# A change to a kernel

A Trainium2 kernel in raw Bass. Each change is traced through the code before it is run; then its result is given, and at the end why.

## The inputs

The reference program's inputs, by name, type and shape:

~~~text
x: float32 [6250, 256]
src: int32 [100000]
dst: int32 [100000]
edge_attr_64: float32 [100000, 64]
edge_type_6: int32 [100000]
edge_weight: float32 [100000]
node_type_3: int32 [6250]
L0_gnn_ln_g: float32 [256]
L0_gnn_ln_b: float32 [256]
L0_gnn_Wq: float32 [256, 256]
L0_gnn_bq: float32 [256]
L0_gnn_Wk: float32 [256, 256]
L0_gnn_bk: float32 [256]
L0_gnn_Wv: float32 [256, 256]
L0_gnn_bv: float32 [256]
L0_gnn_Wo: float32 [256, 256]
L0_gnn_bo: float32 [256]
L0_gnn_Wdk: float32 [256, 64]
L0_gnn_bdk: float32 [256]
L0_gnn_Wdv: float32 [256, 64]
L0_gnn_bdv: float32 [256]
L1_gnn_Wk: float32 [3, 256, 256]
L1_gnn_bk: float32 [3, 256]
L1_gnn_Wq: float32 [3, 256, 256]
L1_gnn_bq: float32 [3, 256]
L1_gnn_Wv: float32 [3, 256, 256]
L1_gnn_bv: float32 [3, 256]
L1_gnn_Wa: float32 [3, 256, 256]
L1_gnn_ba: float32 [3, 256]
L1_gnn_rel_pri: float32 [6, 4]
L1_gnn_rel_att: float32 [6, 4, 64, 64]
L1_gnn_rel_msg: float32 [6, 4, 64, 64]
L1_gnn_skip: float32 [3]
L1_gnn_ln_g: float32 [3, 256]
L1_gnn_ln_b: float32 [3, 256]
~~~

## The kernel

This version passes the check below. Parts that the changes do not touch are left out, as marked.

~~~python
from contextlib import ExitStack
import numpy as np
import concourse.bass as bass
from concourse import mybir
F32 = mybir.dt.float32
F32R = mybir.dt.float32r
BF16 = mybir.dt.bfloat16
I32 = mybir.dt.int32
ALU = mybir.AluOpType
ACT = mybir.ActivationFunctionType
AX = mybir.AxisListType.X
ds = bass.ds
P = 128
N, E, D, R = 6250, 100000, 256, 64
TYPES, RELS, HEADS = 3, 6, 4
DK = D // HEADS
HALF = D // P
EPS = 1e-5
CUTOFF = 5.0
SUB = 21
SEG = SUB * RELS
GROUP = 124
GROUPS = -(-N // GROUP)
SUBS = -(-N // SUB)
BATCHES_0 = -(-N // P)
NP = BATCHES_0 * P
MINI = 4
# ... lines 28 to 33 stand in the diff
U, U1 = 8, 6
BIG = 2.0 ** 100
# ... lines 36 to 39 left out
RANGE_ROWS, SUB_COLS, RANGE_COLS = 100, 3, 4
RANGES = RANGE_ROWS * RANGE_COLS
# ... lines 42 to 47 stand in the diff
    def __init__(self, i, off, unroll):
        self.i, self.off, self.unroll = i, off, unroll
    def slot(self, depth):
        return self.off % depth
    def prev(self, n=1):
        return Item(self.i, self.off - n, self.unroll)
# ... lines 54 to 62 left out
def wait(eng, sem, item, lag=0, per=1, extra=0):
    value = item.count(lag, per, extra)
    if not (isinstance(value, int) and value <= 0):
        eng.wait_ge(sem, value)
# ... lines 67 to 69 left out
def wait_slot(eng, sems, item, dmas=1):
    eng.wait_ge(sems[item.slot(item.unroll)], item.round() * (16 * dmas))
def wait_pair(eng, sems, item):
    eng.wait_ge(sems[item.slot(2)], item.i * (8 * item.unroll) + 16 * (item.off // 2))
# ... lines 74 to 90 left out
def run_chunks(eng, steps, stages, unroll):
    most = max(lag for lag, _ in stages)
    for s in range(2 * unroll):
        for lag, f in stages:
            if s >= lag:
                f(Item(s // unroll, s % unroll - lag, unroll))
    with eng.Fori(2, steps) as i:
        for u in range(unroll):
            for lag, f in stages:
                f(Item(i, u - lag, unroll))
    for e in range(most):
        for lag, f in stages:
            if e < lag:
                f(Item(steps, e - lag, unroll))
def halves(ap):
    return ap.rearrange("(c p) n -> p c n", p=P)
def build(nc, x, rec, edge_feat_t, node_type, w0, out):
    with ExitStack() as top:
        def sem(name):
            return nc.alloc_semaphore(name=name)
        def sems(name, n):
            return [sem(f"{name}{k}") for k in range(n)]
        def keep(name, shape, dt=F32):
# ... lines 114 to 121 stand in the diff
        agg_xh_d = dram("agg0_and_x_plus_h", [GROUPS * GROUP + P, 2 * D])
        who_d = dram("nodes_by_type", [BATCHES * P, 2], I32)
        x1h1_d = dram("x1_and_h1", [BATCHES * P, 2 * D])
        kv1_d = dram("kv1_table", [NP, 2 * D])
        qrel_d = dram("q_by_relation", [NP * RELS, D])
        acc_d = dram("acc1_table", [SUBS * SEG + P, HEADS * (DK + 1)])
# ... lines 128 to 135 stand in the diff
        before = nc.snapshot_sems()
        prepare(nc, c)
# ... lines 138 to 142 left out
        c.update(w1=w1, w1_loaded=w1_loaded)
# ... lines 144 to 150 left out
        c.update(w2=w2, w2_loaded=w2_loaded)
        edges_1(nc, c)
        nodes_out(nc, c)
def prepare(nc, c):
    sem = c["sem"]
    w0 = c["w0"]
    ROW = PER_PART // MINI
    with ExitStack() as ctx:
# ... lines 159 to 166 stand in the diff
        span = sb("span", [REAL_PARTS, 2, ROW])
        inner = sb("inner", [REAL_PARTS, 2, ROW])
        order = sb("order", [REAL_PARTS, 2, REAL_PARTS])
        ends = sb("ends", [P, 2, REAL_PARTS])
# ... lines 171 to 180 left out
        row = sb("row", [1, 2, RANGES])
        lo_f, hi_f, len_f = row[:, 0, :], sb("hi_f", [1, RANGES]), sb("len_f", [1, RANGES])
        of_subs = slice(0, SUBS)
# ... lines 184 to 208 left out
        loaded, consts_loaded = sem("prep_loaded"), sem("prep_consts")
# ... lines 210 to 214 left out
        rec_ready, stored = sem("rec_ready"), sem("prep_stored")
        range_ready, range_turned = sem("range_ready"), sem("range_turned")
        kinds_loaded, so_far_ready, counts_summed = sem("kinds_loaded"), sem("so_far_ready"), sem("type_counts_summed")
        in_batch_ready, in_lane_ready, who_summed = sem("in_batch_ready"), sem("in_lane_ready"), sem("who_summed")
# ... lines 219 to 224 stand in the diff
                sp.dma_start(rec_in[:], c["rec"].rearrange("(p t) f -> p t f", p=P)).then_inc(loaded, 16)
                sp.dma_start(kind_in[:], c["node_type"].rearrange("o (p j) -> (o p) j", p=P)
                             ).then_inc(kinds_loaded, 16)
                sp.dma_start(ahead[:], w0["ahead"]).then_inc(kinds_loaded, 16)
                sp.dma_start(lane[:], w0["lane"].to_broadcast([P, P])).then_inc(kinds_loaded, 16)
                sp.dma_start(node_id[:], w0["node_id"]).then_inc(kinds_loaded, 16)
                sp.dma_start(c["ident"][:], w0["ident"]).then_inc(consts_loaded, 16)
                sp.dma_start(order[:], w0["order"]).then_inc(consts_loaded, 16)
# ... lines 233 to 244 stand in the diff
                sp.wait_ge(stored, 48)
            @block.gpsimd
# ... lines 247 to 255 left out
            def _(act):
                act.wait_ge(clipped, 1)
                act.wait_ge(filled, 1)
                act.activation(cosine[:], clip[:], ACT.Sin, bias=half_pi[:],
                               scale=-float(np.pi) / CUTOFF).then_inc(cosine_ready, 1)
# ... lines 261 to 287 left out
            def _(dve):
                links = [0]
                def link(ins):
                    ins.then_inc(link_sem, 1)
                    links[0] += 1
                    dve.wait_ge(link_sem, links[0])
                dve.memset(half_pi[:], float(np.pi) / 2).then_inc(filled, 1)
# ... lines 295 to 301 stand in the diff
                dve.wait_ge(kinds_loaded, 80)
                for t in range(TYPES):
                    link(dve.tensor_scalar(of_type[:, t, :], kind_in[:], float(t), None, ALU.is_equal))
# ... lines 305 to 325 left out
                link(dve.tensor_copy(spot_i[:], spot_f[:]))
                link(dve.tensor_scalar(batch_i[:], spot_i[:], P.bit_length() - 1, None, ALU.arith_shift_right))
# ... lines 328 to 334 stand in the diff
                link(dve.tensor_reduce(span[:, 1, ::-1], minis, AX, ALU.min))
                dve.tensor_tensor_scan(inner[:, 0, :], span[:, 0, :], span[:, 0, :], -1.0,
# ... lines 337 to 340 left out
                dve.tensor_scalar(clip[:], clip[:], CUTOFF, None, ALU.min).then_inc(clipped, 1)
# ... lines 342 to 360 left out
                link(dve.tensor_scalar(edge_range[:, 1, :], full[:, 1, :], -1.0, float(2 * REAL_PARTS - 1),
                                       ALU.mult, ALU.add))
                dve.tensor_scalar(row_of[:, 1, :], edge_range[:, 1, :], float(REAL_PARTS), None,
# ... lines 364 to 374 stand in the diff
                def lanes(ap, m):
                    return ap.rearrange("p (o n) -> p o n", o=1).to_broadcast([P, m, ap.shape[1]])
                dve.tensor_tensor(in_batch[:], lanes(lane[0:P, 0:BATCHES], BATCHES_0), spread(batch_f[:], BATCHES),
                                  ALU.is_equal).then_inc(in_batch_ready, 1)
                dve.wait_ge(in_batch_ready, 1)
                dve.tensor_tensor(in_batch[:], in_batch[:], spread(node_id[:], BATCHES), ALU.mult).then_inc(in_batch_ready, 1)
                for j in range(0, BATCHES_0, LANE_STEP):
                    some = slice(j, j + LANE_STEP)
                    dve.tensor_tensor(in_lane[:, some], lanes(lane[0:P, :], LANE_STEP), spread(lane_f[:, some], P),
                                      ALU.is_equal).then_inc(in_lane_ready, 1)
# ... lines 385 to 390 left out
                dve.tensor_scalar(edge_range[:], partial[:], float(MINIS), None, ALU.min).then_inc(range_ready, 1)
# ... lines 392 to 394 left out
                dve.tensor_scalar(who[:, :, 1], who_p[:], float(NOBODY), None, ALU.add).then_inc(who_ready, 1)
                dve.wait_ge(range_turned, 1)
                dve.tensor_copy(row[:, 0, :], row_p[0][:])
                dve.tensor_copy(row[:, 1, :], row_p[1][:]).then_inc(range_ready, 1)
                dve.wait_ge(range_ready, 2)
# ... lines 400 to 405 stand in the diff
                link(dve.tensor_scalar(a0, len_f[:, of_groups], float(m0 - 1), None, ALU.add))
                link(dve.tensor_scalar(a0, a0, m0.bit_length() - 1, None, ALU.arith_shift_right))
# ... lines 408 to 422 left out
def nodes_0(nc, c):
    sem, sems = c["sem"], c["sems"]
    w0 = c["w0"]
    UN = 4
    with ExitStack() as ctx:
        def sb(name, shape, dt=F32):
            return ctx.enter_context(nc.sbuf_tensor(name, shape, dt))
        def ps(name, shape):
            return ctx.enter_context(nc.psum_tensor(name, shape, F32))
# ... lines 432 to 443 left out
        kv = [sb(f"kv0{k}", [P, 2 * D]) for k in range(4)]
# ... lines 445 to 464 left out
        held, tail_stored = sem("node0_held"), sem("q0_tail_stored")
# ... lines 466 to 644 left out
def edges_0(nc, c):
    sem, sems = c["sem"], c["sems"]
    w0 = c["w0"]
    with ExitStack() as ctx:
        def sb(name, shape, dt=F32):
            return ctx.enter_context(nc.sbuf_tensor(name, shape, dt))
        def ps(name, shape, dt=F32):
            return ctx.enter_context(nc.psum_tensor(name, shape, dt))
        PAIR = T0 // 2
        AHEAD = 4
        TILE_ORDER = tuple(h * PAIR + t for t in range(PAIR) for h in range(2))
        BIAS_REST = 32
        w_raw, b_raw = sb("w_edge_raw", [P, 2 * D]), sb("b_edge_raw", [P, 2 * D])
        w_lead, w_rest = sb("w_edge_lead", [P, 2 * D], F32R), sb("w_edge_rest", [P, 2 * D], F32R)
# ... lines 659 to 665 stand in the diff
        q_blk = [sb(f"q_blk{k}", [P, Q_ROW]) for k in range(U)]
        keep = [sb(f"keep{k}", [GROUP, 1]) for k in range(U)]
        kv = [sb(f"kv{k}", [P, T0, 2 * D]) for k in range(AHEAD)]
        hot = [sb(f"hot{k}", [P, T0, GROUP], BF16) for k in range(4)]
        hot_w = [sb(f"hot_weighted{k}", [P, T0, GROUP]) for k in range(2)]
        hotT = [sb(f"hotT{k}", [GROUP, T0, P], F32R) for k in range(2)]
        gates = [sb(f"gates{k}", [P, T0, 2 * D]) for k in range(2)]
        attn = [sb(f"attn{k}", [P, T0]) for k in range(2)]
        attn_act = [sb(f"attn_act{k}", [P, T0]) for k in range(2)]
        weight = [sb(f"weight{k}", [P, T0]) for k in range(2)]
# ... lines 676 to 685 left out
        loaded, gathered = sems("edge0_loaded", U), sems("kv0_gathered", U)
        keep_ready, hot_ready, hot_w_ready = sem("keep_ready"), sem("hot_ready"), sem("hot_weighted")
        hotT_turned, hotT_ready = sem("hotT_turned"), sem("hotT_ready")
        gates_summed, gates_ready = sem("gates_summed"), sem("gates_ready")
        qe_ready, qk_ready, attn_ready = sem("qe_ready"), sem("qk_ready"), sem("attn_ready")
        attn_act_ready, weight_ready = sem("attn_act_ready"), sem("weight_ready")
        msg_ready, msg_summed, total_ready = sem("msg_ready"), sem("msg_summed"), sem("total_ready")
        stored, held, iota_ready = sem("total_stored"), sem("edge0_held"), sem("iota_0_ready")
        LOADS = 3
        def first_of(s):
            return q_blk[s][:, 2 * D:Q_ROW]
        with nc.Block() as block:
            @block.sync
            def _(sp):
                sp.wait_ge(filled, 1)
                for h in range(2):
                    sp.dma_start(w_raw[h * R:(h + 1) * R, :], w0["w_edge"]).then_inc(w_loaded, 16)
                    for row in (h * R, h * R + BIAS_REST):
                        sp.dma_start(b_raw[row:row + 1, :], w0["b_edge"]).then_inc(w_loaded, 16)
                steps = chunk_steps(sp, c["steps0"])
                blk, k_in, first, n, at, quad, row, done = (
# ... lines 707 to 710 left out
                def load(it):
# ... lines 712 to 717 left out
                    edge = sp.snap(at, min_val=0, max_val=EP - CH0)
# ... lines 719 to 756 left out
            def _(pool):
                steps = chunk_steps(pool, c["steps0"])
# ... lines 759 to 773 left out
            def _(act):
                steps = chunk_steps(act, c["steps0"])
# ... lines 776 to 780 left out
                def hot_out(it):
                    k = it.slot(2)
                    wait(act, hotT_turned, it)
                    wait(act, qe_ready, it, 2)
                    act.copy(hotT[k][:], hotT_p[:]).then_inc(hotT_ready, 1)
# ... lines 786 to 812 left out
            def _(dve):
# ... lines 814 to 819 left out
                dve.tensor_copy(ident16[:], c["ident"][:])
                dve.tensor_scalar(iota_0[:], c["iota"][:, 0:GROUP], c["lane_col"][:], None, ALU.subtract).then_inc(iota_ready, 1)
# ... lines 822 to 827 left out
                for h in range(2):
                    row = slice(h * R + BIAS_REST, h * R + BIAS_REST + 1)
                    dve.tensor_tensor(b_rows[row, :], b_raw[row, :], b_lead[row, :], ALU.subtract).then_inc(w_ready, 1)
                dve.wait_ge(iota_ready, 1)
                steps = chunk_steps(dve, c["steps0"])
                def one_hot(it):
                    s = it.slot(U)
                    wait_slot(dve, loaded, it, LOADS)
                    wait(dve, hot_w_ready, it, 4)
                    dve.scalar_tensor_tensor(hot[it.slot(4)][:],
                                             iota_0[:].rearrange("p (o n) -> p o n", o=1).to_broadcast([P, T0, GROUP]),
                                             first_of(s), rec[s][:, :, 1:2].to_broadcast([P, T0, GROUP]),
                                             ALU.add, ALU.is_equal).then_inc(hot_ready, 1)
                def same_block(it):
                    s = it.slot(U)
                    last = s if isinstance(it.i, int) and it.index == 0 else it.prev().slot(U)
                    wait(dve, total_ready, it, U)
                    dve.tensor_tensor(keep[s][:], first_of(s)[0:GROUP], first_of(last)[0:GROUP],
                                      ALU.is_equal).then_inc(keep_ready, 1)
                def q_times_k(it):
                    wait(dve, qe_ready, it)
                    wait_slot(dve, gathered, it, T0)
                    dve.tensor_tensor(qe_p[:], qe_p[:], kv[it.slot(AHEAD)][:, :, 0:D], ALU.mult).then_inc(qk_ready, 1)
                def split_rest(it):
                    k, s = it.slot(2), it.slot(U)
                    wait(dve, lead_ready, it)
                    wait(dve, gates_summed, it, 2, per=T0)
                    dve.tensor_tensor(rest[k][:], feat[s][:], lead[k][:], ALU.subtract).then_inc(rest_ready, 1)
                def scores(it):
                    k = it.slot(2)
                    wait(dve, gates_ready, it, per=T0)
# ... lines 859 to 865 left out
                def add_total(it):
# ... lines 867 to 869 left out
                    wait(dve, stored, it, U, per=16)
                    wait(dve, total_ready, it, 1)
                    dve.scalar_tensor_tensor(total[s][0:GROUP], total[it.prev().slot(U)][0:GROUP], keep[s][:],
                                             sum_p[:, k, :], ALU.mult, ALU.add).then_inc(total_ready, 1)
                def weights(it):
# ... lines 875 to 881 stand in the diff
                    dve.sem_inc(held, 1)
                    wait_slot(dve, gathered, it, T0)
                    dve.sem_inc(held, 1)
                    wait(dve, gates_ready, it, per=T0)
                    dve.sem_inc(held, 1)
                    dve.tensor_tensor(msg[k][:], kv[it.slot(AHEAD)][:, :, D:2 * D], gates[k][:, :, D:2 * D],
                                      ALU.mult).then_inc(msg_ready, 1)
# ... lines 889 to 891 left out
            def _(pe):
                pe.wait_ge(w_ready, 3)
                steps = chunk_steps(pe, c["steps0"])
                def turn(it):
                    wait(pe, hot_ready, it)
                    wait(pe, hotT_ready, it, 1)
# ... lines 898 to 900 left out
                def edge_gates(it):
                    k = it.slot(2)
                    wait(pe, rest_ready, it)
                    for pair in range(PAIR):
                        for at in (2 * pair, 2 * pair + 1):
                            if not (isinstance(it.i, int) and it.index == 0):
                                pe.wait_ge(gates_ready, it.count(2, T0, at + 1))
# ... lines 908 to 917 left out
                def q_of_edges(it):
# ... lines 919 to 937 left out
def nodes_1(nc, c):
    sem, sems = c["sem"], c["sems"]
    w0 = c["w0"]
    UN = 4
    KINDS = TYPES * HALF
    with ExitStack() as ctx:
        def sb(name, shape, dt=F32):
            return ctx.enter_context(nc.sbuf_tensor(name, shape, dt))
        def ps(name, shape):
            return ctx.enter_context(nc.psum_tensor(name, shape, F32))
# ... lines 948 to 963 left out
        kv = [sb(f"kv1{k}", [P, 2 * D]) for k in range(UN)]
# ... lines 965 to 987 left out
        held = sem("node1_held")
# ... lines 989 to 991 left out
        def rounds(eng, sem_list, it, depth, per=16):
# ... lines 993 to 997 left out
        with nc.Block() as block:
# ... lines 999 to 1097 left out
            def _(dve):
# ... lines 1099 to 1107 left out
                kind = dve.alloc_register("bias_kind")
# ... lines 1109 to 1165 left out
            def _(pe):
                kind = pe.alloc_register("weight_kind")
# ... lines 1168 to 1188 left out
                def sum_parts(it, dst, cols):
                    k = it.slot(2)
                    t = pe.snap(kind, min_val=0, max_val=TYPES - 1)
                    for a in range(HALF):
                        lead, rest = hT_lead[k][:, a, :], hT_rest[k][:, a, :]
                        row = ds(t * HALF + a, 1)
# ... lines 1195 to 1229 left out
def edges_1(nc, c):
    sem, sems = c["sem"], c["sems"]
    w0 = c["w0"]
    with ExitStack() as ctx:
        def sb(name, shape, dt=F32):
            return ctx.enter_context(nc.sbuf_tensor(name, shape, dt))
        def ps(name, shape, dt=F32):
            return ctx.enter_context(nc.psum_tensor(name, shape, dt))
# ... lines 1238 to 1245 stand in the diff
        far = [sb(f"far{k}", [SEG, T1, P]) for k in range(U1)]
        hot = [sb(f"hot1{k}", [P, T1, SEG]) for k in range(U1)]
        hotT = [sb(f"hotT1{k}", [SEG, T1, P]) for k in range(U1)]
        qk = [sb(f"qk1{k}", [P, T1, HEADS, DK]) for k in range(2)]
        lanes = [sb(f"score_lanes{k}", [P, T1, LANE]) for k in range(U1)]
        score = [t[:, :, 0:HEADS] for t in lanes]
        scoreT = [sb(f"scoreT{k}", [T1 * LANE, P]) for k in range(2)]
# ... lines 1253 to 1257 left out
        diff = [sb(f"diff{k}", [P, T1, HEADS]) for k in range(2)]
        capped = [sb(f"capped{k}", [P, T1, HEADS]) for k in range(2)]
        wv = [sb(f"wv{k}", [P, T1, HEADS, DK + 1]) for k in range(2)]
        faded = [sb(f"faded{k}", [SEG, HEADS, DK + 1]) for k in range(2)]
# ... lines 1262 to 1278 stand in the diff
        with nc.Block() as block:
            @block.sync
            def _(sp):
# ... lines 1282 to 1289 stand in the diff
                    sp.reg_mov(used[k], SUBS)
                sp.reg_mov(blk, 0)
                sp.reg_mov(k_in, 0)
# ... lines 1293 to 1303 stand in the diff
                    flag = sp.snap(later, min_val=0, max_val=1)
                    wait(sp, drop_ready, it, U1)
                    sp.sem_inc(held, 1)
# ... lines 1307 to 1313 stand in the diff
                        w2 = c["w2"]
                        for dst, src in ((w2["m_rel"][:], w0["m_rel"]),
                                         (w2["w_a"][:], w0["w_a"].rearrange("(a p) n -> p a n", p=P)),
# ... lines 1317 to 1319 left out
                            sp.dma_start(dst, src).then_inc(c["w2_loaded"], 16)
# ... lines 1321 to 1328 left out
                def store(it):
# ... lines 1330 to 1334 left out
                    wait(sp, stored, it, 1, per=16)
                    sp.sem_inc(held, 1)
                    sp.dma_start(c["acc_d"][ds(b * SEG, P), :], acc[k][:].rearrange("s h e -> s (h e)")
                                 ).then_inc(stored, 16)
                run_chunks(sp, steps, ((0, load), (9, store)), U1)
                sp.wait_ge(stored, Item(steps, -1, U1).count(per=16))
# ... lines 1341 to 1343 left out
            def _(pool):
                pool.wait_ge(filled, FILLS)
                steps = chunk_steps(pool, c["steps1"])
                def gather(it):
                    k = it.slot(U1)
                    wait_slot(pool, loaded, it, LOADS)
# ... lines 1350 to 1355 stand in the diff
                            bass.IndirectOffsetOnAxis(ap=rec[k][:, t, 0:1].bitcast(I32), axis=0)
                        ).then_inc(gathered[k], 16)
                def fade_acc(it):
# ... lines 1359 to 1362 left out
                    pool.tensor_tensor(faded[it.slot(2)][:], acc[last][0:SEG], fade[s][:].rearrange(
                        "s (h o) -> s h o", o=1).to_broadcast([SEG, HEADS, DK + 1]), ALU.mult).then_inc(faded_ready, 1)
                run_chunks(pool, steps, ((5, fade_acc), (0, gather)), U1)
            @block.scalar
            def _(act):
                steps = chunk_steps(act, c["steps1"])
                def distances(it):
# ... lines 1370 to 1376 stand in the diff
                    wait(act, far_ready, it)
                    wait(act, of_edge_ready, it, U1)
                    act.activation(hotT[k][:], far[k][:], ACT.Relu, bias=c["one"][0:SEG, :],
                                   scale=-1.0 / BIG).then_inc(hotT_ready, 1)
                def weights(it):
                    k = it.slot(2)
                    wait(act, capped_ready, it)
                    wait(act, summed, it, 2)
                    act.activation(wv[k][:, :, :, DK], capped[k][:], ACT.Exp).then_inc(weight_ready, 1)
                def weigh(it):
# ... lines 1387 to 1393 stand in the diff
                    ins.then_inc(wv_ready, 1)
                def fades(it):
                    s = it.slot(U1)
                    wait(act, drop_ready, it)
                    wait(act, faded_ready, it, U1)
                    act.activation(fade[s][:], drop[s][:], ACT.Exp).then_inc(fade_ready, 1)
# ... lines 1400 to 1408 stand in the diff
                    dve.memset(peak[k][:], 0.0)
                    dve.memset(acc[k][:], 0.0).then_inc(filled, 1)
                dve.memset(zeros[:], 0.0).then_inc(filled, 1)
                for k in range(U1):
# ... lines 1413 to 1426 stand in the diff
                    wait_slot(dve, gathered, it, T1)
                    wait(dve, score_ready, it, 2)
                    dve.tensor_tensor(qk[k][:].rearrange("p t h e -> p t (h e)"), qe_p[:, 0:T1, :], kv[s][:, :, 0:D],
                                      ALU.mult).then_inc(qk_ready, 1)
                def scores(it):
                    wait(dve, qk_ready, it)
                    wait(dve, diff_ready, it, U1)
                    dve.tensor_reduce(score[it.slot(U1)], qk[it.slot(2)][:], AX, ALU.add).then_inc(score_ready, 1)
                def maxima(it):
# ... lines 1436 to 1438 left out
                    wait(dve, far_ready, it)
# ... lines 1440 to 1447 left out
                def new_peak(it):
# ... lines 1449 to 1454 left out
                def peak_drop(it):
                    s = it.slot(U1)
                    wait(dve, peak_ready, it)
                    wait(dve, fade_ready, it, U1)
                    dve.scalar_tensor_tensor(drop[s][:], peak[it.prev().slot(U1)][:], par[s][0:SEG, 2:3], peak[s][:],
                                             ALU.add, ALU.subtract).then_inc(drop_ready, 1)
# ... lines 1461 to 1480 stand in the diff
                pe.wait_ge(filled, FILLS)
                steps = chunk_steps(pe, c["steps1"])
                def q_of_edges(it):
                    k, s = it.slot(U1), it.slot(U1)
                    wait(pe, hotT_ready, it)
                    wait(pe, qk_ready, it, 1)
# ... lines 1487 to 1496 stand in the diff
                    wait(pe, scoreT_ready, it)
# ... lines 1498 to 1504 left out
                def peaks_of_edges(it):
# ... lines 1506 to 1508 left out
                    for t in range(T1):
                        ins = pe.matmul(peak_p[:, t, :], hotT[k][:, t, :], peak[it.slot(U1)][:],
                                        start=True, stop=True)
                    ins.then_inc(of_edge_ready, 1)
# ... lines 1513 to 1525 stand in the diff
    w0 = c["w0"]
# ... lines 1527 to 1529 left out
    with ExitStack() as ctx:
        def sb(name, shape, dt=F32):
            return ctx.enter_context(nc.sbuf_tensor(name, shape, dt))
        def ps(name, shape):
            return ctx.enter_context(nc.psum_tensor(name, shape, F32))
# ... lines 1535 to 1581 left out
        stored, held = sems("out_stored", UN), sem("out_held")
        rows_filled, keep_ready, bias_ready = sem("b_a_rows_zero"), sem("keep_h_ready"), sem("b_a_parts")
        types_spread, kinds_ready, diag_ready = sem("types_spread"), sem("kinds_ready"), sem("keep_diag_ready")
        LANE, ROWS = 32, 96
# ... lines 1586 to 1595 left out
        with nc.Block() as block:
# ... lines 1597 to 1622 left out
            def _(pool):
                kind = pool.alloc_register("kind_pool")
# ... lines 1625 to 1691 left out
            def _(dve):
# ... lines 1693 to 1722 left out
                for j in range(PARTS):
                    row = slice(j * LANE, j * LANE + 1)
# ... lines 1725 to 1819 left out
            def _(pe):
                kind = pe.alloc_register("kind_pe")
# ... lines 1822 to 1862 left out
def device_arrays(a):
    def f(name):
        return np.ascontiguousarray(a[name])
    def padded(v, n, fill=0):
        out = np.full((n,) + v.shape[1:], fill, v.dtype)
# ... lines 1868 to 1873 stand in the diff
    rec[:, 3] = padded(f("edge_weight"), EP).view(np.int32)
    a_rel, m_rel = np.zeros((P, HALF, RELS, P), np.float32), np.zeros((P, RELS, HALF, P), np.float32)
    prior = np.empty((P, HALF, RELS), np.float32)
# ... lines 1877 to 1890 left out
    spread_head = np.zeros((P // 4, HEADS, SEG), np.float32)
    for h in range(HEADS):
        spread_head[h, h, :] = 1.0
# ... lines 1894 to 1899 stand in the diff
        "node_type": padded(f("node_type_3").astype(np.int32, copy=False), NP)[None, :],
        "w_qkv": np.concatenate([f("L0_gnn_Wq").T, f("L0_gnn_Wk").T, f("L0_gnn_Wv").T], 1),
# ... lines 1902 to 1941 left out
~~~

## The check

Each version is built for the chip and then run in the instruction-level simulator with its race detector on. The run must end, and the outputs must be finite and agree with the reference within bounds. A version can fail by a data race, a semaphore race, a deadlock, NaN or inf, wrong values, a read of memory that it has not written, or a refusal by the build. The simulator fills memory that was never written with NaN and refuses most reads of bytes that still belong to an earlier tile.

## Change 1, to the kernel above

~~~diff
--- before.py
+++ after.py
@@ -28,6 +28,7 @@
 MINIS = E // MINI
 PER_PART = 800
 EP = P * PER_PART
+THIRD = -(-EP // (3 * P)) * P
 REAL_PARTS = E // PER_PART
 T0, T1 = 4, 3
 CH0, CH1 = T0 * P, T1 * P
@@ -42,6 +43,7 @@
 BATCHES = (NP + TYPES * (P - 1)) // P
 Q_TAIL = (GROUPS - 1) * GROUP + P - NP
 NOBODY = 1 << 13
+assert MINI == T1 + 1 and MINIS < 1 << 15 and THIRD * (2 * T1 - 1) % P == 0
 assert SUBS <= RANGE_ROWS * SUB_COLS and REAL_PARTS * PER_PART == E
 assert GROUPS <= RANGE_ROWS and (SUBS - 1) * SUB * RELS + P <= NP * RELS
 class Item:
@@ -114,8 +116,8 @@
             return top.enter_context(nc.sbuf_tensor(name, shape, dt))
         def dram(name, shape, dt=F32):
             return nc.dram_tensor(name, shape, dt, kind="Internal").ap()
-        rec_d = dram("edge_records", [EP, 4])
-        key_d = dram("segment_keys", [1, EP])
+        rec_d = dram("edge_records", [EP, 3])
+        key_d = dram("segment_keys_by_third", [2 * T1 - 1, THIRD])
         reach_d = dram("mini_reach", [2 * REAL_PARTS, PER_PART // MINI])
         q0_d = dram("q0_table", [NP + Q_TAIL, Q_ROW])
         kv0_d = dram("kv0_table", [NP, 2 * D])
@@ -128,8 +130,9 @@
         ident = keep("ident", [P, P])
         iota, lane_col = keep("iota", [P, SEG]), keep("lane_col", [P, 1])
         eps, one, minus_big = keep("eps", [P, 1]), keep("one", [P, 1]), keep("minus_big", [P, 1])
-        runs0, runs1 = keep("runs0", [1, GROUPS + 1, 2], I32), keep("runs1", [1, SUBS + 1, 2], I32)
+        runs0, runs1 = keep("runs0", [1, GROUPS + 1, 2], I32), keep("runs1", [1, SUBS + 1, 4], I32)
         lo0, n0, lo1, n1 = runs0[:, :, 0], runs0[:, :, 1], runs1[:, :, 0], runs1[:, :, 1]
+        third1, at1 = runs1[:, :, 2], runs1[:, :, 3]
         steps0, steps1 = keep("steps0", [1, 1], I32), keep("steps1", [1, 1], I32)
         type_of = keep("type_of_batch", [1, BATCHES], I32)
         c = dict(locals())
@@ -159,8 +162,11 @@
         def sb(name, shape, dt=F32):
             return ctx.enter_context(nc.sbuf_tensor(name, shape, dt))
         rec_in = sb("rec_in", [P, PER_PART, 4], I32)
-        rec_out = sb("rec_out", [P, PER_PART, 4])
-        key = sb("key", [P, PER_PART])
+        rec_out = sb("rec_out", [P, PER_PART, 3])
+        KEYS = (2 * T1 - 1) * THIRD // P
+        ends_in = sb("ends_in", [P, 2, KEYS], I32)
+        thirds = sb("thirds", [1, 4, SUBS], I32)
+        key = sb("key", [P, KEYS])
         clip = sb("clip", [P, PER_PART])
         cosine = sb("cosine", [P, PER_PART])
         half_pi = sb("half_pi", [P, 1])
@@ -219,6 +225,7 @@
         who_ready = sem("who_ready")
         LANE_STEP = 7
         link_sem = sem("prep_chain")
+        ends_loaded, key_ready = sem("ends_loaded"), sem("key_ready")
         with nc.Block() as block:
             @block.sync
             def _(sp):
@@ -233,12 +240,14 @@
                 sp.dma_start(bounds[:].rearrange("p a c -> p (a c)"), w0["bounds"]).then_inc(consts_loaded, 16)
                 sp.dma_start(c["lane_col"][:], w0["lane"].rearrange("o p -> p o")).then_inc(kinds_loaded, 16)
                 sp.dma_start(c["iota"][:], w0["iota"].to_broadcast([P, SEG])).then_inc(consts_loaded, 16)
+                sp.dma_start(ends_in[:], w0["ends"].rearrange("a (p w) -> p a w", p=P)).then_inc(ends_loaded, 16)
                 sp.wait_ge(reach_ready, 2)
                 sp.dma_start(c["reach_d"].rearrange("(a p) m -> p a m", p=REAL_PARTS),
                              reach[:]).then_inc(reach_stored, 16)
                 sp.wait_ge(rec_ready, 1)
                 sp.dma_start(c["rec_d"].rearrange("(p t) f -> p t f", p=P), rec_out[:]).then_inc(stored, 16)
-                sp.dma_start(c["key_d"].rearrange("o (p t) -> (o p) t", p=P), key[:]).then_inc(stored, 16)
+                sp.wait_ge(key_ready, 1)
+                sp.dma_start(c["key_d"].rearrange("r j -> (r j)").rearrange("(p w) -> p w", p=P), key[:]).then_inc(stored, 16)
                 sp.wait_ge(who_ready, 2)
                 sp.dma_start(c["who_d"].rearrange("(g p) i -> g (p i)", p=P),
                              who[:].rearrange("g p i -> g (p i)")).then_inc(stored, 16)
@@ -295,7 +304,8 @@
                 dve.memset(c["eps"][:], EPS)
                 dve.memset(c["one"][:], 1.0)
                 dve.memset(c["minus_big"][:], -BIG)
-                for table, fill in ((c["lo0"], MINIS), (c["lo1"], MINIS), (c["n0"], 1), (c["n1"], 1)):
+                for table, fill in ((c["lo0"], MINIS), (c["lo1"], MINIS), (c["n0"], 1), (c["n1"], 1),
+                                    (c["third1"], MINI * MINIS % T1), (c["at1"], MINI * MINIS // T1)):
                     link(dve.memset(table, fill))
                 link(dve.memset(zeros[:], 0.0))
                 link(dve.memset(start[:], 0.0))
@@ -328,7 +338,7 @@
                 link(dve.tensor_copy(batch_f[:], batch_i[:]))
                 link(dve.scalar_tensor_tensor(lane_f[:], batch_f[:], -float(P), spot_f[:], ALU.mult, ALU.add))
                 dve.wait_ge(loaded, 16)
-                dst, src, kind = rec_in[:, :, 1], rec_in[:, :, 0], rec_in[:, :, 2]
+                dst, src = rec_in[:, :, 1], rec_in[:, :, 0]
                 weight = rec_in[:, :, 3].bitcast(F32)
                 minis = rec_in[0:REAL_PARTS, :, 1].rearrange("p (m e) -> p m e", e=MINI)
                 dve.tensor_reduce(span[:, 0, :], minis, AX, ALU.max)
@@ -364,11 +374,12 @@
                                   ALU.max).then_inc(rows_ready, 1)
                 dve.tensor_copy(rec_out[:, :, 0].bitcast(I32), src)
                 dve.tensor_copy(rec_out[:, :, 1], dst)
-                link(dve.scalar_tensor_tensor(key[:], dst, float(RELS), kind, ALU.mult, ALU.add))
-                dve.tensor_copy(rec_out[:, :, 2], key[:])
+                dve.wait_ge(ends_loaded, 16)
+                dve.scalar_tensor_tensor(key[:], ends_in[:, 0, :], float(RELS), ends_in[:, 1, :], ALU.mult,
+                                         ALU.add).then_inc(key_ready, 1)
                 dve.wait_ge(cosine_ready, 1)
                 link(dve.tensor_scalar(cosine[:], cosine[:], 0.5, 0.5, ALU.mult, ALU.add))
-                dve.scalar_tensor_tensor(rec_out[:, :, 3], weight, CUTOFF, cosine[:],
+                dve.scalar_tensor_tensor(rec_out[:, :, 2], weight, CUTOFF, cosine[:],
                                          ALU.is_lt, ALU.mult).then_inc(rec_ready, 1)
                 def spread(ap, n):
                     return ap.rearrange("p (j o) -> p j o", o=1).to_broadcast([P, ap.shape[1], n])
@@ -400,6 +411,16 @@
                 link(dve.tensor_scalar(hi_f[:], row[:, 1, :], -1.0, float(MINIS), ALU.mult, ALU.add))
                 link(dve.tensor_tensor(len_f[:], hi_f[:], lo_f, ALU.subtract))
                 dve.tensor_copy(c["lo1"][:, 0:SUBS], lo_f[:, of_subs])
+                f = lo_f[:, of_subs]
+                g, left, more, whole = (thirds[:, j, :] for j in range(4))
+                link(dve.tensor_scalar(g, f, 341.0, None, ALU.mult))
+                link(dve.tensor_scalar(g, g, 10, None, ALU.arith_shift_right))
+                link(dve.scalar_tensor_tensor(left, g, -3.0, f, ALU.mult, ALU.add))
+                link(dve.tensor_scalar(more, left, 11.0, None, ALU.mult))
+                link(dve.tensor_scalar(more, more, 5, None, ALU.arith_shift_right))
+                link(dve.tensor_tensor(whole, g, more, ALU.add))
+                link(dve.scalar_tensor_tensor(c["third1"][:, 0:SUBS], whole, -3.0, f, ALU.mult, ALU.add))
+                dve.scalar_tensor_tensor(c["at1"][:, 0:SUBS], whole, 4.0, c["third1"][:, 0:SUBS], ALU.mult, ALU.add)
                 dve.tensor_copy(c["lo0"][:, 0:GROUPS], lo_f[:, of_groups])
                 m0, m1 = CH0 // MINI, CH1 // MINI
                 a0, a1 = c["n0"][:, 0:GROUPS], c["n1"][:, 0:SUBS]
@@ -659,7 +680,7 @@
         b_lead, b_rows = sb("b_edge_lead", [P, 2 * D], F32R), sb("b_edge_rows", [P, 2 * D], F32R)
         ones, ones_r = sb("edge_ones", [P, P]), sb("edge_ones_r", [P, P], F32R)
         ident16 = sb("edge_ident16", [P, P], BF16)
-        rec = [sb(f"rec{k}", [P, T0, 4]) for k in range(U)]
+        rec = [sb(f"rec{k}", [P, T0, 3]) for k in range(U)]
         feat = [sb(f"feat{k}", [P, PAIR, P]) for k in range(U)]
         lead = [sb(f"feat_lead{k}", [P, PAIR, P], F32R) for k in range(2)]
         rest = [sb(f"feat_rest{k}", [P, PAIR, P], F32R) for k in range(2)]
@@ -875,7 +896,7 @@
                     k, s = it.slot(2), it.slot(U)
                     wait(dve, attn_act_ready, it)
                     wait(dve, hot_w_ready, it, 2)
-                    dve.tensor_tensor(weight[k][:], attn_act[k][:], rec[s][:, :, 3], ALU.mult).then_inc(weight_ready, 1)
+                    dve.tensor_tensor(weight[k][:], attn_act[k][:], rec[s][:, :, 2], ALU.mult).then_inc(weight_ready, 1)
                 def messages(it):
                     k, s = it.slot(2), it.slot(U)
                     wait(dve, msg_summed, it, 2)
@@ -1238,8 +1259,8 @@
         LANE = 32
         spread_head = sb("spread_head", [T1 * LANE, HEADS, SEG])
         zeros = sb("edge1_zeros", [P, T1, HEADS])
-        rec = [sb(f"rec1{k}", [P, T1, 4]) for k in range(U1)]
-        key = [sb(f"key{k}", [P, CH1]) for k in range(U1)]
+        rec = [sb(f"rec1{k}", [P, T1, 3]) for k in range(U1)]
+        key = [sb(f"key{k}", [P, T1, P]) for k in range(U1)]
         qrel = [sb(f"qrel1{k}", [P, D]) for k in range(U1)]
         par = [sb(f"par1{k}", [P, 3]) for k in range(U1)]
         kv = [sb(f"kv1c{k}", [P, T1, 2 * D]) for k in range(U1)]
@@ -1262,17 +1283,20 @@
         acc = [sb(f"acc{k}", [P, HEADS, DK + 1]) for k in range(U1)]
         qe_p = ps("qe1_p", [P, 4, D])
         score_p = ps("score_p", [SEG, T1, HEADS, P])
-        scoreT_p = ps("scoreT_p", [T1 * LANE, P])
-        peak_p = ps("peak_p", [P, T1, HEADS])
+        hot_p = ps("hot1_p", [P, T1, SEG])
+        small_p = ps("scoreT_and_peak_p", [P, P + T1 * HEADS])
+        scoreT_p = small_p[0:T1 * LANE, 0:P]
+        peak_p = small_p[:, P:].rearrange("p (t h) -> p t h", t=T1)
         sum_p = ps("sum1_p", [SEG, HEADS, DK + 1])
         const_loaded, filled = sem("edge1_consts"), sem("edge1_filled")
         loaded, gathered = sems("edge1_loaded", U1), sems("kv1_gathered", U1)
-        far_ready, hot_ready, hotT_ready = sem("far1"), sem("hot1"), sem("hotT1")
+        far_ready, hot_ready, hotT_ready, hot_turned = sem("far1"), sem("hot1"), sem("hotT1"), sem("hot1_turned")
         qe_ready, qk_ready, score_ready = sem("qe1"), sem("qk1"), sem("score1")
         score_turned, scoreT_ready, spread_ready = sem("score_turned"), sem("scoreT_ready"), sem("score_spread")
         top_ready, peak_ready, drop_ready = sem("top_ready"), sem("peak_ready"), sem("drop_ready")
         of_edge_ready, diff_ready, capped_ready = sem("peak_of_edge"), sem("diff_ready"), sem("capped_ready")
-        weight_ready, fade_ready, wv_ready = sem("weight1"), sem("fade_ready"), sem("wv_ready")
+        weight_ready, fade_ready = sem("weight1"), sem("fade_ready")
+        wv_ready, last_wv_ready = sem("wv_ready"), sem("last_wv_ready")
         summed, faded_ready, acc_ready = sem("wv_summed"), sem("faded_ready"), sem("acc_ready")
         stored, held = sem("acc_stored"), sem("edge1_held")
         LOADS, FILLS = 4, 2 * U1 + 1
@@ -1282,8 +1306,8 @@
                 for t in range(T1):
                     sp.dma_start(spread_head[t * LANE:(t + 1) * LANE, :, :], w0["spread_head"]).then_inc(const_loaded, 16)
                 steps = chunk_steps(sp, c["steps1"])
-                blk, k_in, first, n, at, row, later, done = (sp.alloc_register(name + "1") for name in (
-                    "blk", "k_in", "first", "n", "at", "row", "later", "done"))
+                blk, k_in, first, n, third, column, at, row, later, done = (sp.alloc_register(name + "1") for name in (
+                    "blk", "k_in", "first", "n", "third", "column", "at", "row", "later", "done"))
                 used = [sp.alloc_register(f"used1{k}") for k in range(U1)]
                 used_ago = [sp.alloc_register(f"used_ago1{k}") for k in range(U1)]
                 for k in range(U1):
@@ -1293,11 +1317,16 @@
                 def load(it):
                     k = it.slot(U1)
                     b = sp.snap(blk, min_val=0, max_val=SUBS)
-                    sp.reg_load((first, n), c["runs1"][0:1, ds(b, 1), :])
+                    sp.reg_load((first, n), c["runs1"][0:1, ds(b, 1), 0:2])
+                    sp.reg_load((third, column), c["runs1"][0:1, ds(b, 1), 2:4])
                     sp.reg_mul(at, k_in, CH1 // MINI)
                     sp.reg_add(at, at, first)
                     sp.reg_mul(at, at, MINI)
                     edge = sp.snap(at, min_val=0, max_val=EP - CH1)
+                    sp.reg_mul(at, k_in, P)
+                    sp.reg_add(at, at, column)
+                    keys = sp.snap(at, min_val=0, max_val=THIRD - P)
+                    phase = sp.snap(third, min_val=0, max_val=T1 - 1)
                     sp.reg_alu(row, blk, SUBS - 1, ALU.min)
                     sub = sp.snap(row, min_val=0, max_val=SUBS - 1)
                     sp.reg_alu(later, k_in, 1, ALU.min)
@@ -1307,7 +1336,7 @@
                     sp.dma_start(rec[k][:], c["rec_d"][ds(edge, CH1), :].rearrange("(p t) f -> p t f", t=T1)
                                  ).then_inc(loaded[k], 16)
                     sp.dma_start(qrel[k][:], c["qrel_d"][ds(sub * SEG, P), :]).then_inc(loaded[k], 16)
-                    sp.dma_start(key[k][:], c["key_d"][:, ds(edge, CH1)].to_broadcast([P, CH1])
+                    sp.dma_start(key[k][:], c["key_d"][ds(phase, T1), ds(keys, P)].rearrange("(o t) p -> o t p", o=1).to_broadcast([P, T1, P])
                                  ).then_inc(loaded[k], 16)
                     sp.dma_start(par[k][:], w0["par1"][ds(flag * P, P), ds(sub * 3, 3)]).then_inc(loaded[k], 16)
                     if isinstance(it.i, int) and it.index == U1:
@@ -1350,6 +1379,8 @@
                     pool.sem_inc(held, 1)
                     wait(pool, wv_ready, it, U1)
                     pool.sem_inc(held, 1)
+                    wait(pool, last_wv_ready, it, U1)
+                    pool.sem_inc(held, 1)
                     for t in range(T1):
                         pool.indirect_dma_start(
                             kv[k][:, t, :], None, c["kv1_d"],
@@ -1370,7 +1401,7 @@
                     s, k = it.slot(U1), it.slot(U1)
                     wait_slot(act, loaded, it, LOADS)
                     wait(act, top_ready, it, U1, per=HEADS)
-                    act.activation(far[k][:], key[s][0:SEG].rearrange("s (p t) -> s t p", t=T1), ACT.Abs,
+                    act.activation(far[k][:], key[s][0:SEG], ACT.Abs,
                                    bias=par[s][0:SEG, 0:1], scale=BIG).then_inc(far_ready, 1)
                 def transposed_hot(it):
                     k = it.slot(U1)
@@ -1387,7 +1418,7 @@
                     k, s = it.slot(2), it.slot(U1)
                     wait(act, weight_ready, it)
                     wait_slot(act, gathered, it, T1)
-                    for t in range(T1):
+                    for t in range(T1 - 1):
                         for h in range(HEADS):
                             ins = act.activation(wv[k][:, t, h, 0:DK], kv[s][:, t, D + h * DK:D + (h + 1) * DK],
                                                  ACT.Copy, scale=wv[k][:, t, h, DK:DK + 1])
@@ -1400,9 +1431,13 @@
                 def scoreT_out(it):
                     wait(act, score_turned, it)
                     wait(act, spread_ready, it, 2)
-                    act.copy(scoreT[it.slot(2)][:], scoreT_p[:]).then_inc(scoreT_ready, 1)
+                    act.copy(scoreT[it.slot(2)][:], scoreT_p).then_inc(scoreT_ready, 1)
+                def hot_out(it):
+                    wait(act, hot_turned, it)
+                    wait(act, summed, it, U1)
+                    act.copy(hot[it.slot(U1)][:], hot_p[:]).then_inc(hot_ready, 1)
                 run_chunks(act, steps, ((4, weights), (4, weigh), (2, scoreT_out), (0, distances), (0, transposed_hot),
-                                        (4, fades)), U1)
+                                        (1, hot_out), (4, fades)), U1)
             @block.vector
             def _(dve):
                 for k in range(U1):
@@ -1413,14 +1448,6 @@
                     dve.memset(lanes[k][:], 0.0).then_inc(filled, 1)
                 dve.wait_ge(filled, FILLS)
                 steps = chunk_steps(dve, c["steps1"])
-                def one_hot(it):
-                    s = it.slot(U1)
-                    wait_slot(dve, loaded, it, LOADS)
-                    wait(dve, summed, it, U1)
-                    dve.scalar_tensor_tensor(hot[s][:],
-                                             c["iota"][:].rearrange("p (o n) -> p o n", o=1).to_broadcast([P, T1, SEG]),
-                                             par[s][:, 1:2], rec[s][:, :, 2:3].to_broadcast([P, T1, SEG]),
-                                             ALU.add, ALU.is_equal).then_inc(hot_ready, 1)
                 def q_times_k(it):
                     k, s = it.slot(2), it.slot(U1)
                     wait(dve, qe_ready, it)
@@ -1461,20 +1488,27 @@
                 def below_peak(it):
                     wait(dve, of_edge_ready, it)
                     wait(dve, capped_ready, it, 2)
-                    dve.tensor_tensor(diff[it.slot(2)][:], score[it.slot(U1)], peak_p[:],
+                    dve.tensor_tensor(diff[it.slot(2)][:], score[it.slot(U1)], peak_p,
                                       ALU.subtract).then_inc(diff_ready, 1)
                 def cap(it):
                     wait(dve, diff_ready, it)
                     wait(dve, weight_ready, it, 2)
                     dve.tensor_tensor(capped[it.slot(2)][:], diff[it.slot(2)][:], zeros[:],
                                       ALU.min).then_inc(capped_ready, 1)
+                def weigh_last(it):
+                    k, s = it.slot(2), it.slot(U1)
+                    wait(dve, weight_ready, it)
+                    t = T1 - 1
+                    dve.tensor_tensor(wv[k][:, t, :, 0:DK], kv[s][:, t, D:2 * D].rearrange("p (h e) -> p h e", e=DK),
+                                      wv[k][:, t, :, DK:DK + 1].to_broadcast([P, HEADS, DK]),
+                                      ALU.mult).then_inc(last_wv_ready, 1)
                 def add_acc(it):
                     wait(dve, summed, it)
                     wait(dve, faded_ready, it)
                     wait(dve, stored, it, U1, per=16)
                     dve.tensor_tensor(acc[it.slot(U1)][0:SEG], faded[it.slot(2)][:], sum_p[:], ALU.add).then_inc(acc_ready, 1)
-                run_chunks(dve, steps, ((2, q_times_k), (4, below_peak), (2, scores), (4, cap),
-                                        (3, maxima), (5, add_acc), (3, new_peak), (0, one_hot), (3, peak_drop)), U1)
+                run_chunks(dve, steps, ((2, q_times_k), (4, below_peak), (2, scores), (4, cap), (3, maxima),
+                                        (4, weigh_last), (3, new_peak), (5, add_acc), (3, peak_drop)), U1)
             @block.tensor
             def _(pe):
                 pe.wait_ge(const_loaded, 16 * T1)
@@ -1487,10 +1521,17 @@
                     for t in range(T1):
                         ins = pe.matmul(qe_p[:, t, :], hotT[k][:, t, :], qrel[s][0:SEG], start=True, stop=True)
                     ins.then_inc(qe_ready, 1)
+                def turn_hot(it):
+                    k = it.slot(U1)
+                    wait(pe, hotT_ready, it)
+                    wait(pe, hot_ready, it, 1)
+                    for t in range(T1):
+                        ins = pe.transpose(hot_p[:, t, :], hotT[k][:, t, :], c["ident"][0:SEG, 0:SEG])
+                    ins.then_inc(hot_turned, 1)
                 def turn_scores(it):
                     wait(pe, score_ready, it)
                     wait(pe, scoreT_ready, it, 1)
-                    pe.transpose(scoreT_p[:], lanes[it.slot(U1)][:].rearrange("p t c -> p (t c)"),
+                    pe.transpose(scoreT_p, lanes[it.slot(U1)][:].rearrange("p t c -> p (t c)"),
                                  c["ident"][:]).then_inc(score_turned, 1)
                 def spread(it):
                     k = it.slot(2)
@@ -1513,13 +1554,14 @@
                 def sum_values(it):
                     k, s = it.slot(2), it.slot(U1)
                     wait(pe, wv_ready, it)
+                    wait(pe, last_wv_ready, it)
                     wait(pe, hot_ready, it)
                     wait(pe, acc_ready, it, 1)
                     for t in range(T1):
                         ins = pe.matmul(sum_p[:], hot[s][:, t, :], wv[k][:, t].rearrange("p h e -> p (h e)"),
                                         start=t == 0, stop=t == T1 - 1)
                     ins.then_inc(summed, 1)
-                run_chunks(pe, steps, ((5, sum_values), (1, q_of_edges), (2, turn_scores), (3, peaks_of_edges),
+                run_chunks(pe, steps, ((5, sum_values), (1, q_of_edges), (2, turn_scores), (1, turn_hot), (3, peaks_of_edges),
                                        (2, spread)), U1)
 def nodes_out(nc, c):
     sem, sems = c["sem"], c["sems"]
@@ -1868,6 +1910,7 @@
         out[:v.shape[0]] = v
         return out
     rec = np.empty((EP, 4), np.int32)
+    end_at = np.minimum(np.arange(2 * T1 - 1)[:, None] + T1 * np.arange(THIRD), EP - 1)
     rec[:, 0] = padded(f("src").astype(np.int32, copy=False), EP)
     rec[:, 1] = padded(f("dst").astype(np.int32, copy=False), EP, RELS * N)
     rec[:, 2] = padded(f("edge_type_6").astype(np.int32, copy=False), EP)
@@ -1894,6 +1937,7 @@
     return {
         "x": padded(f("x"), NP),
         "rec": rec,
+        "ends": rec[:, 1:3].T[:, end_at].reshape(2, -1),
         "edge_feat_t": np.ascontiguousarray(
             padded(f("edge_attr_64"), EP).reshape(EP // T0, 2, T0 // 2, R).transpose(1, 3, 2, 0)).reshape(
                 2 * R, T0 // 2, EP // T0),
~~~

### Trace

1. Diff in order.
- Constants: `THIRD` and an assert.
- DRAM: `rec_d` 4 to 3 columns; `key_d` becomes `[5, THIRD]`.
- `runs1` gains `third1` and `at1`.
- `prepare`: narrower `rec_out`; new `ends_in`, `thirds`, `ends_loaded`, `key_ready`; weight moves to column 2; division by 3 on DVE.
- `edges_0`: `rec` is 3 wide and weight is column 2.
- `edges_1` memory: `key` is `[P, T1, P]`, new `hot_p`, and `small_p` holds `scoreT_p` and `peak_p`.
- `edges_1` SP: two more registers and a two-offset key load.
- `edges_1` compute: DVE `one_hot` goes; PE `turn_hot` and ACT `hot_out` come; `weigh` does t=0,1 and DVE `weigh_last` does t=2; `add_acc` moves.
- Host: `ends`.

2. Sizes. 102400/384 rounds up to 267, so `THIRD` = 34176. Then 5*34176 = 170880 = 128*1335, and `KEYS` = 1335. The assert holds: 4 = 3+1 and 25000 < 32768. `ends` is [2, 5, 34176] reshaped to [2, 170880]; its DMA view [128, 2, 1335] matches `ends_in`. The key is at most 37500*6 = 225000 plus a type, exact in fp32.

3. Does the load fetch the right keys? Row r, column j holds edge r+3j. The load needs edge e0+3p+t, with e0 = 4f+384k. With f = 3w+r, e0 mod 3 = r and e0//3 = 4w+r+128k. The code forms `at1` = 4*whole+third and adds `k_in`*P. For r=2, 8//3 = 2, as required. Fill values: 100000 mod 3 = 1 and 100000//3 = 33333. The largest e0 is 102016, giving column 34005, below `THIRD - P` = 34048. Rows reach 2+3 = 5, the table height. The activation writes `far[k][:, t, p]` in the same order as the former rearrange.

4. Is the shift division exact? For f = 25000, 341f = 8525000, below 2^24. g falls short of f/3 by at most 8.14 plus a floor, so `left` lies in 0..27. Then 11*left>>5: 23 gives 7, 26 gives 8 (286/32), 27 gives 9. All equal left//3. Each producer is wrapped in `link` before its reader; `third1` too, before `at1` reads it. The shift acts on an I32 tile.

5. `prepare` synchronisation. `ends_in` is loaded before SP's wait on `reach_ready`; DVE waits `ends_loaded` 16. `key_ready` is raised before DVE waits for the cosine, so SP's `key_ready` wait after `rec_ready` is already satisfiable. `stored` counts rec, key and who: 48. The removed link protected only the copy of `key` into `rec_out`, which is gone. Columns 0, 1 and 2 of `rec_out` are all written before `rec_ready`; DVE is a strict FIFO. Added space is -3200+2140+10680+4768+2392 = 16780 bytes; the printed tiles of `prepare` are small beside 208 KiB.

6. Record consumers. `edges_0` reads dst in column 1 and weight in 2. `edges_1` reads only column 0. Old column 2's sole printed reader was `one_hot`, removed. No stale index remains in printed lines.

7. PSUM banks in `edges_1`: `qe_p` 4096 B = 2, `score_p` 6144 B = 3, `hot_p` 1512 B = 1, `small_p` 560 B = 1, `sum_p` 1040 B = 1. Eight in all, if each tensor starts a bank.

8. Is `hot` right and protected? `hotT` is relu(1-far/BIG): 1 at a match, 0 otherwise. Transposing [126,128] with a 126x126 identity gives [128,126], the slice shape of `hot_p`. `turn_hot(n)` waits `hotT_ready(n)` and `hot_ready(n-1)`, so the single `hot_p` was copied out. `hot_out(n)` waits `summed(n-6)`, freeing the slot. `hotT` is overwritten after `of_edge_ready(n-6)`, raised by PE after `turn_hot(n-6)`; matmuls complete in program order.

9. Waits lost with `one_hot`: `loaded` and `summed`. DVE's `par` read in `peak_drop` follows `maxima`, which waits `far_ready`, raised after ACT waited for `loaded`. `summed` moved to `hot_out`. Reload of `key` and `par` waits `drop_ready(n-6)`, downstream of both `far_ready` and the score chain.

10. `weigh_last`. It waits `weight_ready`; ACT passed `summed(n-2)` before writing, so `wv[k]` is free. DVE already waited `gathered` for n in `q_times_k`. ACT's `weigh` writes t=0,1, DVE t=2: disjoint bytes. `sum_values` waits both semaphores and the gather waits both at lag 6. The shapes [P,4,64] and [P,4,1] broadcast agree, and both SBUF inputs start at quadrant 0.

11. Deadlock? Step s: DVE does qk(s-2), below(s-4), scores(s-2), cap(s-4), maxima(s-3), weigh_last(s-4), new_peak(s-3), add_acc(s-5), peak_drop(s-3). ACT `weights(s-4)` needs cap, before `weigh_last`. PE `sum_values(s-5)` needs `last_wv(s-5)` and `acc_ready(s-6)`, both from step s-1. `turn_hot(s-1)` needs `hotT(s-1)` and `hot(s-2)`, from ACT step s-1. `peaks(s-3)` needs `new_peak(s-3)`, which needs no PE work later than `spread(s-3)` at step s-1. Prologue item 0 meets these in the same order, and the last items drain by lag. No cycle appears.

12. Shared `small_p` bank. Bytes are disjoint: columns 0..127 and 128..139. `turn_scores(s-2)` follows `below_peak(s-4)` through `score_ready`. But is ACT `scoreT_out(s-2)` ordered against PE `peaks(s-3)` or DVE `below_peak(s-3)`? No printed wait does so: `spread`, which waits `scoreT_ready`, comes after `peaks`, and the waits of `peaks_of_edges` are left out. The Trainium skill's page "PSUM — Partial Sum Buffer" says two engines on one bank and quadrant collide even on different columns, reads included. So on silicon this is an exposure. ACT runs eight copies between `weight_ready` and `scoreT_out`, so overlap is conceivable. The `edges_0` code reads `sum_p[:, k, :]` in a two-way rotation, halves that would fit one bank at 256 columns; its shape and PE waits are left out, so it settles nothing.

13. Do the shared start flags spoil data? Every matmul into `small_p` is complete in one instruction; `first_mm` clears bits, not data. Values survive.

14. SP gains two registers plus snaps; the limit is not stated. `held` gains increments but no printed wait on it.

15. Weighing: arithmetic, lifetimes and counts close. The riskiest access is `small_p` shared by three engines: byte races are closed by `scoreT_ready`, `score_turned`, `of_edge_ready` and `peak_ready`, while bank-level ordering stays open. The forecast is a pass, with a bank conflict as the main alternative.

Verdict before the run: it passes the check (chance of passing: 70 in 100).

### Result

The version failed with a data race.

~~~text
PsumBankConflict: PSUM bank conflict (core 0): PE WRITE(scoreT_and_peak_p) and the earlier Activation READ(scoreT_and_peak_p) both use PSUM bank 6, partitions 0-31, and nothing orders them: the earlier instruction is Activation instruction #3052 and engine PE is only synchronized with Activation instructions through #3051.
Prior Instruction I-13053 : ACT TensorCopy wait:S[score_turned]>=2 out=[dt.float32@scoreT1_set:[[128, 96], [1, 128]]] in=[dt.float32@scoreT_and_peak_p_set:[[140, 96], [1, 128]]]  update:S[scoreT_ready]++1
Current Instruction I-14446 :  PE Matmult wait:S[peak_ready]>=1 out=[dt.float32@scoreT_and_peak_p_set+128:[[140, 128], [1, 4]]] in=[dt.float32@peak0_set:[[4, 126], [1, 4]], dt.float32@hotT10_set:[[384, 126], [1, 128]]] start_tensor_calc=True stop_tensor_calc=True tile_size=(128, 128) tile_position=(0, 0) 
~~~

## Trying a fix

Step 12 found it: Activation's `score_turned>=2` read is `scoreT_out` of item 1; PE's `peak_ready>=1` write is `peaks_of_edges` of item 0, in bank 6 of `small_p`. Running `spread` first supplies its `scoreT_ready` wait before that write, also while draining.

~~~diff
--- before.py
+++ after.py
@@ -1562,6 +1562,6 @@
                                         start=t == 0, stop=t == T1 - 1)
                     ins.then_inc(summed, 1)
-                run_chunks(pe, steps, ((5, sum_values), (1, q_of_edges), (2, turn_scores), (1, turn_hot), (3, peaks_of_edges),
-                                       (2, spread)), U1)
+                run_chunks(pe, steps, ((5, sum_values), (1, q_of_edges), (2, turn_scores), (1, turn_hot), (2, spread),
+                                       (3, peaks_of_edges)), U1)
 def nodes_out(nc, c):
     sem, sems = c["sem"], c["sems"]
~~~

PE now passes `scoreT_ready` for item s-2 before writing item s-3's peaks, and `below_peak` inherits that order through `of_edge_ready`. `score_ready` already orders the opposite reuse. No count or space changes. `scoreT_out` and `maxima` need no peak write of the same step, so no cycle appears, although the left-out waits of `spread` remain a risk. Another hidden fault is possible, but a pass is the likelier outcome. Chance of passing: 86 in 100.

The patched version passed the check.

The run confirms that placing `spread` before `peaks_of_edges` orders the reported pair and that the new stage order does not deadlock. It is a simulator result: the patched version was not run on a chip. The patch cures the fault, without a new wait. It gives up issuing a step's `peaks_of_edges` ahead of `spread`, so the peak matmuls now also stand behind `spread`'s left-out waits.

## Why change 1 failed

What must be ordered is every pair of accesses by two engines to one bank and quadrant, as the message and the Trainium skill's page "PSUM — Partial Sum Buffer" have it. Before the change `scoreT_p` and `peak_p` were separate tensors in separate banks, which protected these lines. On a chip the pair is exposed whenever the two overlap in time: error 1004 and mostly wrong reads (not run).

The trace in hindsight. Step 12 found the pair and the rule, then left it open. Step 15 turned "bank-level ordering stays open" into a pass, with the byte ordering as comfort, although disjoint bytes do not matter to a bank.

The printed orders and the message decide it. In the failing version `peaks_of_edges(n)` comes before `spread(n+1)` in PE's list, and the last printed ACT wait before it is `hot_ready` of item n+1, signalled before ACT reaches `scoreT_out(n+1)`. The left-out waits of `peaks_of_edges` cannot be read here, but the message shows that they do not supply the order: PE is synchronized with Activation only through #3051, and the copy is #3052.

Its other pair, `below_peak(s-3)` against `scoreT_out(s-2)`, was ordered by no printed wait either. In the patched version the same stage order covers it: `of_edge_ready` of item s-3 is raised only after PE has passed `scoreT_ready` of item s-2.

To carry over. When two PSUM tensors are merged into one bank, list every access by each engine and require that each cross-engine pair in the same quadrant be ordered, by one wait or by a chain of waits, reads and disjoint columns included. A wait that an engine reaches only after its access does not put that access behind the other engine's.
